# A change to a kernel

A Trainium2 kernel in raw Bass. Each change is traced through the code before it is run; then its result is given, and at the end why.

## The inputs

From the reference program:

~~~python
kernel_name = 'mk_macaron_d1_jaxref_r4_6ff480'
_drawn_inputs = setup_inputs
def setup_inputs(seed: int=0):
    np.random.seed(seed)
    _w = jnp.asarray
    def _L0_attn_setup():
        import jax, jax.numpy as jnp
        import numpy as np
        B, L, D_INNER, D_STATE, DT_RANK = (4, 256, 512, 16, 128)
        key = jax.random.key(seed)
        ks = jax.random.split(key, 4)
        x = jax.random.normal(ks[0], (B, L, D_INNER), dtype=jnp.float32)
        W_x = jax.random.normal(ks[1], (DT_RANK + 2 * D_STATE, D_INNER), dtype=jnp.float32) * 0.02
        W_dt = jax.random.uniform(ks[2], (D_INNER, DT_RANK), dtype=jnp.float32, minval=-0.1, maxval=0.1)
        b_dt = jax.random.normal(ks[3], (D_INNER,), dtype=jnp.float32) * 0.02
        A_log = jnp.log(jnp.tile(jnp.arange(1, D_STATE + 1, dtype=jnp.float32)[None, :], (D_INNER, 1)))
        D_param = jnp.ones((D_INNER,), dtype=jnp.float32)
        return {'x': x, 'W_x': W_x, 'W_dt': W_dt, 'b_dt': b_dt, 'A_log': A_log, 'D_param': D_param}
    _L0_attn_in = _L0_attn_setup()
    def _L0_ffn_setup():
        import jax, jax.numpy as jnp
        import numpy as np
        EPS = 1e-08
        def _quantize(w):
            gamma = jnp.mean(jnp.abs(w))
            return jnp.clip(jnp.round(w / (gamma + EPS)), -1.0, 1.0)
        def _bitlinear(x, w):
            return jnp.matmul(x, _quantize(w).T)
        key = jax.random.key(seed)
        k1, k2, k3, k4 = jax.random.split(key, 4)
        d, h = (512, 1408)
        x = jax.random.normal(k1, (4, 512, d), dtype=jnp.float32)
        w1 = jax.random.normal(k2, (h, d), dtype=jnp.float32)
        w2 = jax.random.normal(k3, (h, d), dtype=jnp.float32)
        w3 = jax.random.normal(k4, (d, h), dtype=jnp.float32)
        return {'x': x, 'w1': w1, 'w2': w2, 'w3': w3}
    _L0_ffn_in = _L0_ffn_setup()
    _d = {'L0_attn_x': _L0_attn_in['x'], 'L0_attn_W_x': _L0_attn_in['W_x'], 'L0_attn_W_dt': _L0_attn_in['W_dt'], 'L0_attn_b_dt': _L0_attn_in['b_dt'], 'L0_attn_A_log': _L0_attn_in['A_log'], 'L0_attn_D_param': _L0_attn_in['D_param'], 'L0_ffn_w1': _L0_ffn_in['w1'], 'L0_ffn_w2': _L0_ffn_in['w2'], 'L0_ffn_w3': _L0_ffn_in['w3']}
    _x0 = _d['L0_attn_x']
    _d['L0_attn_x'] = jax.random.normal(jax.random.fold_in(jax.random.key(seed), 1), (1, 2048, 512), dtype=_x0.dtype)
    del _x0
    return _d
def setup_inputs(seed=0):
    import zlib
    import numpy as np
    out = dict(_drawn_inputs(seed))
    spreads = {'L0_attn_D_param': (1.0, 0.6)}
    factors = {'L0_attn_W_x': 8.0, 'L0_attn_W_dt': 8.0, 'L0_attn_b_dt': 34.483, 'L0_attn_A_log': 8.0}
    for name, (base, spread) in spreads.items():
        noise = np.random.default_rng([zlib.crc32(name.encode()), seed]).standard_normal(out[name].shape)
        drawn = base * np.exp(spread * noise) if base else spread * noise
        out[name] = jnp.asarray(drawn.astype(out[name].dtype))
    for name, factor in factors.items():
        out[name] = (out[name] * factor).astype(out[name].dtype)
    return out
~~~

## The kernel

This version passes the check below. Parts that the changes do not touch are left out, as marked.

~~~python
from contextlib import ExitStack
import concourse.bass as bass
from concourse import mybir
F32 = mybir.dt.float32
F16 = mybir.dt.float16
BF16 = mybir.dt.bfloat16
ALU = mybir.AluOpType
ACT = mybir.ActivationFunctionType
P = 128
T, D, H = 2048, 512, 1408
NS, RANK = 16, 128
KD, KH = D // P, H // P
TC = 256
HR = 4
HID_RING = 8
NC = T // TC
BC = 2 * NS
BC3 = 3 * BC
LN_EPS, Q_EPS = 1e-5, 1e-8
X_SCALE = 32.0
HID_SCALE = 2 * X_SCALE
AT_PE = dict(
# ... lines 23 to 27 left out
AT_ACT = dict(
    gate1=[1, 11, 11, 11, 12, 21, 21, 22, 31, 31, 32],
    hi1=[10, 12, 20, 21, 21, 30, 30, 30, 40, 40, 41],
    gate2=[61, 61, 71, 71, 81, 92, 92, 101, 111, 111, 111],
    hi2=[71, 71, 81, 90, 91, 101, 102, 110, 112, 120, 121], square2=21, std2=50, x_hi2=51, square1=71, std1=82,
    dt_raw=102, z0=111, z1=121, logs=122, square0=131, std0=140, x_hi0=150, d_xln=91, bc_mid=122)
AT_DVE = dict(
    hid1=[10, 21, 21, 22, 23, 30, 30, 32, 41, 41, 43],
    res1=[70, 70],
    hid2=[70, 80, 81, 82, 90, 103, 110, 110, 122, 122, 123],
    res2=[140, 151], centre2=22, recip2=53, norm2=60, centre1=73, recip1=92, norm1=93, centre0=133, recip0=143,
    norm0=150, bc_low=132)
AT_POOL = dict(
    lo1=[10, 11, 11, 21, 30, 30, 30, 40, 40, 40, 40],
    lo2=[70, 71, 81, 90, 101, 110, 120, 120, 121, 121, 121], fold_x2=1, fold_sq2=30, x_lo2=41, softplus=140,
    fold_x0=60, x_lo0=141, bc_rest=120, add_x1=91)
def due(times, now):
    return [n for n, t in enumerate(times) if t == now]
def macaron(nc, xT, w_xT, w_dtT, b_dt, a_log, d_param, w1T, w2T, w3T, outT):
    ctx = ExitStack()
    with ctx:
        ctx.enter_context(nc.allow_non_contiguous_dma(reason="small per-channel parameters"))
        def sb(name, shape, dt=F32):
            return ctx.enter_context(nc.sbuf_tensor(name, shape, dt))
        def pb(name, shape):
            return ctx.enter_context(nc.psum_tensor(name, shape, F32))
        def sem(name):
            return ctx.enter_context(nc.semaphore(name))
        q1 = sb("q1", [P, KD, H], F16)
        q2 = sb("q2", [P, KD, H], F16)
        q3 = sb("q3", [P, KH, D], F16)
        shared = sb("shared", [P, 3 * KD * H])
        w_raw = [shared[:, i * KD * H:(i + 1) * KD * H] for i in range(3)]
        taken = [0]
        def carve(n):
            at = taken[0]
            taken[0] += n * KD * TC
            assert taken[0] <= 3 * KD * H
            return shared[:, at:taken[0]].rearrange("p (n k t) -> p n k t", n=n, k=KD)
        states = carve(HR)
        dbx = carve(2)
        prod = carve(2)
        y = carve(1)
        dt = carve(2)
        u = carve(2)
        x1d = carve(2)
        sp_l = carve(1)[:, 0, :, :]
        last_state = sb("last_state", [P, NS, KD])
        wx = sb("wx", [P, KD, RANK])
        wbc = sb("wbc", [P, KD, BC3])
        wdt = sb("wdt", [P, D])
        a_neg = sb("a_neg", [P, KD, NS])
        bdt = sb("bdt", [P, KD])
        dpar = sb("dpar", [P, KD])
        mean_w = sb("mean_w", [P, P])
        ones = sb("ones", [P, P])
        ident = sb("ident", [P, P])
        sel = sb("sel", [BC3, BC], BF16)
        part_sum = sb("part_sum", [P, 3, KD])
        thr = sb("thr", [P, 3, 2])
# ... lines 88 to 92 left out
        xln = sb("xln", [P, KD, TC])
        x2 = sb("x2", [P, 2, KD, TC])
        centred = [sb(f"centred{i}", [P, KD, TC]) for i in range(3)]
        square = [sb(f"square{i}", [P, KD, TC]) for i in range(3)]
# ... lines 97 to 110 left out
        bc_row = [pb(f"bc_row{i}", [P, 2, TC]) for i in range(2)]
# ... lines 112 to 117 left out
        x_loaded = [sem("x_even_loaded"), sem("x_odd_loaded")]
        x2_free = [sem("x2_even_free"), sem("x2_odd_free")]
        consts_ready, sel_zeroed, sel_step = sem("consts_ready"), sem("sel_zeroed"), sem("sel_step")
        ident_zeroed, ident_ready = sem("ident_zeroed"), sem("ident_ready")
# ... lines 122 to 137 left out
        fold_sq = [sem(f"ln{i}_fold_sq") for i in range(3)]
        up_done, tanh_done, hid_done = sem("up_done"), sem("tanh_done"), sem("hid_done")
        hi_done, lo_done = sem("hid_hi_done"), sem("hid_lo_done")
        down_done, down_read = sem("down_done"), sem("down_read")
        dt_raw_mm, bc_mm = sem("dt_raw_mm"), sem("bc_mm")
        dt_raw_done, bc_step = sem("dt_raw_done"), sem("bc_step")
        z_done, z_read = sem("z_done"), sem("z_read")
        sp_plus1 = sem("sp_plus1")
        sp_exp, sp_w, sp_ln, sp_tail = sem("sp_exp"), sem("sp_w"), sem("sp_ln"), sem("sp_tail")
        u_done, d_xln_done, x1d_done = sem("u_done"), sem("d_xln_done"), sem("x1d_done")
        bc_done, decay_done = sem("bc_row_done"), sem("decay_done")
        dbx_done, scan_done = sem("dbx_done"), sem("scan_done")
        prod_done, y_done = sem("prod_done"), sem("y_done")
        state_saved = sem("state_saved")
        def ffn1_pass(chunk):
            return chunk if isinstance(chunk, int) and chunk < 2 else 2 * (chunk - 1)
        def ffn2_pass(chunk):
            return chunk + NC if isinstance(chunk, int) and chunk >= NC - 2 else 2 * chunk + 3
        def bank_of(which, item):
            return work[(which + item) % 3]
        def which_before(f, which):
            return which if isinstance(f, int) and f in (1, 2 * NC - 1) else 1 - which
        def hid_slot(which, h):
            return (h + which * HID_RING // 2) % HID_RING
        W1_CUT = 5
        W_CUTS = [0, 2, 5, 8, KH]
        W_DVE = [(0, 1), (0, 3)]
        DVE_QUARTERS = [sum(w <= m for w, _ in W_DVE) for m in range(3)]
        ACT_QUARTERS = [KD * (m + 1) - DVE_QUARTERS[m] for m in range(3)]
        def first(c):
            return isinstance(c, int) and c == 0
        def last(c):
            return isinstance(c, int) and c == NC - 1
        def before_last(c):
            return isinstance(c, int) and c == NC - 2
        def scan_all(engine, scan_chunk):
            scan_chunk(0, 0)
            with engine.Fori(0, (NC - 4) // 2) as i:
                for j in range(2):
                    scan_chunk(2 * i + 1 + j, (1 + j) % 2)
            for c in range(NC - 3, NC):
                scan_chunk(c, c % 2)
        def bcast(row):
            return row.unsqueeze(1).to_broadcast([P, KD, TC])
        def softplus_tail(waits, engine, c, par):
            waits.wait_ge(sp_w, c + 1)
            engine.tensor_tensor(sp_t[:, :, :], sp_e[:, :, :], sp_t[:, :, :], ALU.subtract).then_inc(sp_tail, 1)
            waits.wait_ge(sp_tail, 3 * c + 1)
            waits.wait_ge(sp_ln, c + 1)
            engine.tensor_tensor(sp_t[:, :, :], sp_l, sp_t[:, :, :], ALU.add).then_inc(sp_tail, 1)
            waits.wait_ge(sp_tail, 3 * c + 2)
            engine.tensor_tensor(dt[:, par, :, :], dt[:, par, :, :], sp_t[:, :, :], ALU.add).then_inc(sp_tail, 1)
            waits.wait_ge(sp_tail, 3 * c + 3)
            engine.tensor_tensor(u[:, par, :, :], dt[:, par, :, :], xln[:, :, :], ALU.mult).then_inc(u_done, 1)
        def fold(waits, engine, summed, count, dst, src):
            engine.tensor_tensor(dst[:, 0:2, :], src[:, 0:2, :], src[:, 2:4, :], ALU.add).then_inc(summed, 1)
            waits.wait_ge(summed, 2 * count - 1)
            engine.tensor_tensor(dst[:, 0, :], dst[:, 0, :], dst[:, 1, :], ALU.add).then_inc(summed, 1)
        def weights(m, lo, hi):
            if m < 2:
                return ((q1, q2)[m][:, :, lo * P:hi * P],
                        w_raw[m].rearrange("p (k h) -> p k h", k=KD)[:, :, lo * P:hi * P])
            return q3[:, lo:hi, :], w_raw[m].rearrange("p (h d) -> p h d", h=KH)[:, lo:hi, :]
        block = ctx.enter_context(nc.Block())
        @block.sync
        def _(sp):
# ... lines 204 to 207 left out
            def load_x(par, tok):
                nc.sync.dma_start(x_in[:, par, :, :], x_v[:, :, tok]).then_inc(x_loaded[par], 16)
            def load_w(m):
                n_tiles = KD if m < 2 else KH
                width = H if m < 2 else D
                raw = w_raw[m].rearrange("p (k h) -> p k h", k=n_tiles)
                cuts = [n_tiles * q // KD for q in range(KD + 1)]
                for q in range(KD):
                    nc.sync.dma_start(raw[:, cuts[q]:cuts[q + 1], :],
                                      w_v[m][:, cuts[q]:cuts[q + 1], :]).then_inc(w_loaded[m][q], 16)
# ... lines 218 to 229 left out
            def tokens(c):
                return slice(c * TC, (c + 1) * TC) if isinstance(c, int) else bass.ds(c * TC, TC)
            def scan_chunk(c, par):
                if not last(c) and not before_last(c):
                    sp.wait_ge(down_read, 2 if first(c) else 4 * c)
                    load_x(par, tokens(c + 2))
                if not first(c):
                    sp.wait_ge(down_read, 2 * ffn2_pass(c - 1) + 2)
                    store(c - 1, 1 - par)
            def store(c, par):
                nc.sync.dma_start(out_v[:, :, tokens(c)], x2[:, par, :, :]).then_inc(x2_free[par], 16)
            scan_all(sp, scan_chunk)
            for pair in range(2):
                sp.wait_ge(down_read, 2 * ffn2_pass(NC - 1) + pair + 1)
                two = slice(2 * pair, 2 * pair + 2)
                nc.sync.dma_start(out_v[:, two, tokens(NC - 1)], x2[:, (NC - 1) % 2, two, :]).then_inc(x2_free[(NC - 1) % 2], 16)
            sp.wait_ge(x2_free[NC % 2], 8 * NC + 16)
            sp.wait_ge(x2_free[(NC - 1) % 2], 8 * NC + 32)
        @block.tensor
        def _(pe):
            def mm(out, lhsT, rhs, start, stop):
                return nc.tensor.matmul(out, lhsT, rhs, start=start, stop=stop)
            def ln_mean_of(i, count, src, bank=stat):
                if src is None:
                    pe.wait_ge(fold_x[i], 2 * count)
                n = KD if src is not None else 1
                for k in range(n):
                    ins = mm(bank[:, 0, :], mean_w[:, :], (square[i] if src is None else src)[:, k, :], k == 0, k == n - 1)
                ins.then_inc(ln_mean[i], 1)
            def ln_var_of(i, count, folded=False, bank=stat):
                if folded:
                    pe.wait_ge(fold_sq[i], 2 * count)
                else:
                    pe.wait_ge(ln_square[i], count)
                n = 1 if folded else KD
                for j in range(TC // P):
                    for k in range(n):
                        ins = mm(bank[:, 1, j:j + 1], square[i][:, k, j * P:(j + 1) * P], mean_w[:, 0:1], k == 0, k == n - 1)
                ins.then_inc(ln_var[i], 1)
            def ln_spread_of(i, count, bank=stat):
                pe.wait_ge(ln_rstd[i], count)
                for j in range(TC // P):
                    ins = mm(bank[:, 1, j * P:(j + 1) * P], rstd[i][:, j:j + 1].to_broadcast([P, P]), ident[:, :], True, True)
                ins.then_inc(ln_spread[i], 1)
# ... lines 274 to 308 left out
            def project_dt_raw(c):
                pe.wait_ge(ln_out[1], c + 1)
                for k in range(KD):
                    ins = mm(stat[:, 0, :], wx[:, k, :], xln[:, k, :], k == 0, k == KD - 1)
                ins.then_inc(dt_raw_mm, 1)
            def project_bc(c, bank):
                for k in range(KD):
                    ins = mm(bank[0:BC3, 1, :], wbc[:, k, :], xln[:, k, :], k == 0, k == KD - 1)
                ins.then_inc(bc_mm, 1)
# ... lines 318 to 327 left out
            def spread(bank, j, row, par):
                return mm(bc_row[bank][:, j, :], sel[:, row:row + 1].to_broadcast([BC3, P]), bc_parts[:, par, :], True, True)
            def rows(c, s, par):
# ... lines 331 to 335 left out
                if not (isinstance(g, int) and g < 3):
                    pe.wait_ge(prod_done, g - 2)
                if s < NS - 1:
                    ins = spread(s % 2, 0, s + 1, par)
# ... lines 340 to 346 left out
            def gamma_of(m):
                pe.wait_ge(abs_summed_act, ACT_QUARTERS[m])
                pe.wait_ge(abs_summed_dve, DVE_QUARTERS[m])
                if m:
                    pe.wait_ge(thr_step, 3 * m - 2)
                for q in range(KD):
                    ins = mm(gamma_bank[:, 0, m:m + 1], ones[:, :], part_sum[:, m, q:q + 1], q == 0, q == KD - 1)
                ins.then_inc(gamma_summed, 1)
# ... lines 355 to 390 left out
            def beside_scan(c, now):
                if not first(c):
                    if now == AT_PE["mean2"]:
                        if last(c):
                            pe.wait_ge(z_read, KD * NC)
                        else:
                            pe.wait_ge(ln_out[0], c + 2)
                        ln_mean_of(2, c, None)
                    if now == AT_PE["var2"]:
                        ln_var_of(2, c, True)
                    if now == AT_PE["spread2"]:
                        ln_spread_of(2, c)
                if not last(c):
                    if now == AT_PE["mean1"]:
                        pe.wait_ge(down_read, 2 * ffn1_pass(c + 1) + 2)
                        if first(c):
                            pe.wait_ge(z_read, KD)
                        else:
                            pe.wait_ge(ln_out[2], c)
                        ln_mean_of(1, c + 2, x1)
                    if now == AT_PE["var1"]:
                        ln_var_of(1, c + 2)
                    if now == AT_PE["spread1"]:
                        ln_spread_of(1, c + 2)
                    if now == AT_PE["xz"]:
                        project_dt_raw(c + 1)
                        project_bc(c + 1, stat)
                    if now == AT_PE["z0"]:
                        project_dt(c + 1, 0, stat)
                    if now == AT_PE["z1"]:
                        project_dt(c + 1, 1, stat)
                if not last(c) and not before_last(c):
                    if now == AT_PE["mean0"]:
                        pe.wait_ge(z_read, KD * (c + 2))
                        ln_mean_of(0, c + 3, None)
                    if now == AT_PE["var0"]:
                        ln_var_of(0, c + 3)
                    if now == AT_PE["spread0"]:
                        ln_spread_of(0, c + 3)
                if not last(c):
                    for h in due(AT_PE["up1"], now):
                        if h == 0:
                            pe.wait_ge(ln_hi[0], c + 2)
                            pe.wait_ge(ln_lo[0], c + 2)
                        ffn_up(ffn1_pass(c + 1), 0, h)
                    for pair in due(AT_PE["down1"], now):
                        ffn_down(ffn1_pass(c + 1), 0, pair)
                if not first(c):
                    for h in due(AT_PE["up2"], now):
                        if h == 0:
                            pe.wait_ge(ln_hi[2], c)
                            pe.wait_ge(ln_lo[2], c)
                        ffn_up(ffn2_pass(c - 1), 1, h)
                    for pair in due(AT_PE["down2"], now):
                        ffn_down(ffn2_pass(c - 1), 1, pair)
            def scan_chunk(c, par):
                for s in range(NS):
                    if s < NS - 1:
                        rows(c, s + 1, par)
                    elif not last(c):
                        rows(c + 1, 0, 1 - par)
                    for place in range(4):
                        beside_scan(c, 10 * s + place)
            scan_all(pe, scan_chunk)
            pe.wait_ge(dbx_done, NS * NC)
            pe.wait_ge(prod_done, NS * NC - 2)
            spread(0, 1, 2 * NS - 1, (NC - 1) % 2).then_inc(bc_done, 1)
            ln_mean_of(2, NC, None)
# ... lines 459 to 467 left out
        def _(act):
            def ln_square_of(i, count):
                act.wait_ge(ln_centred[i], count)
                nc.scalar.activation(square[i][:, :, :], centred[i][:, :, :], ACT.Square).then_inc(ln_square[i], 1)
            def ln_std_of(i, count, bank=stat):
                act.wait_ge(ln_var[i], count)
                s = 1.0 if i == 1 else 1.0 / X_SCALE
                e = 0 if i == 1 else 1
                nc.scalar.activation(std[i][:, :], bank[:, 1, 0:TC // P], ACT.Sqrt, scale=s * s,
                                     bias=zero_eps[:, e:e + 1]).then_inc(ln_std[i], 1)
            def ln_hi_of(i, count, f):
                act.wait_ge(ln_out[i], count)
                if f is not None:
                    act.wait_ge(up_done, KH * f + KH)
                which = 0 if i == 0 else 1
                nc.scalar.activation(x_hi[:, which, :, :], centred[i][:, :, :], ACT.Copy).then_inc(ln_hi[i], 1)
            def gate(f, which, h):
                if not (isinstance(f, int) and KH * f + h < 3):
                    act.wait_ge(hid_done, KH * f + h - (2 if h > 2 else 0))
                act.wait_ge(up_done, KH * f + h + 1)
                nc.scalar.activation(tanh[:, h % 3, :], bank_of(which, h)[:, 0, :], ACT.Tanh,
                                     scale=0.5 / X_SCALE).then_inc(tanh_done, 1)
            def hidden_hi(f, which, h):
                unit = KH * f + h
                act.wait_ge(hid_done, unit + 1)
                if h == 0 and not (isinstance(f, int) and f == 0):
                    act.wait_ge(down_done, 2 * f)
                nc.scalar.activation(hid_hi[:, h, :], hid[:, hid_slot(which, h), :], ACT.Copy).then_inc(hi_done, 1)
            def read_dt_raw(c):
                act.wait_ge(dt_raw_mm, c + 1)
                if not first(c):
                    act.wait_ge(bc_mm, c + 1)
                nc.scalar.activation(dt_raw[:, :], stat[:, 0, :], ACT.Copy).then_inc(dt_raw_done, 1)
            def read_bc(c, par):
                act.wait_ge(bc_step, 5 * c)
                nc.scalar.activation(bc_rest[:, :], stat[0:BC3, 1, :], ACT.Copy)
                if not (isinstance(c, int) and c < 2):
                    act.wait_ge(bc_done, NS * (c - 1) + 2)
                nc.scalar.activation(bc_parts[:, par, :], stat[0:BC3, 1, :], ACT.Copy).then_inc(bc_step, 1)
            def bc_middle(c, par):
                act.wait_ge(bc_step, 5 * c + 2)
                for r in range(1, 3):
                    rows_of = slice(r * BC, (r + 1) * BC)
                    nc.scalar.activation(bc_parts[rows_of, par, :], bc_rest[rows_of, :], ACT.Copy).then_inc(bc_step, 1)
            def d_times_xln(c, par):
                act.wait_ge(ln_out[1], c + 1)
                if not (isinstance(c, int) and c < 2):
                    act.wait_ge(y_done, NS * (c - 2) + 1)
                for m in range(KD):
                    ins = nc.scalar.activation(x1d[:, par, m, :], xln[:, m, :], ACT.Copy, scale=dpar[:, m:m + 1])
                ins.then_inc(d_xln_done, 1)
            def read_z(c, m, par, bank=stat):
                act.wait_ge(z_done, 2 * c + m // 2 + 1)
                nc.scalar.activation(sp_e[:, m, :], bank[:, m % 2, :], ACT.Abs, bias=bdt[:, m:m + 1])
                nc.scalar.activation(dt[:, par, m, :], bank[:, m % 2, :], ACT.Relu,
                                     bias=bdt[:, m:m + 1]).then_inc(z_read, 1)
            def softplus_logs(c):
                act.wait_ge(z_read, KD * (c + 1))
                nc.scalar.activation(sp_e[:, :, :], sp_e[:, :, :], ACT.Exp, scale=-1.0).then_inc(sp_exp, 1)
                act.wait_ge(sp_exp, c + 1)
                if not first(c):
                    nc.scalar.activation(sp_t[:, :, :], sp_e[:, :, :], ACT.Identity, bias=ones[:, 0:1]).then_inc(sp_plus1, 1)
                    act.wait_ge(sp_plus1, c)
                    nc.scalar.activation(sp_t[:, :, :], sp_t[:, :, :], ACT.Identity, bias=minus_one[:, 0:1]).then_inc(sp_w, 1)
                nc.scalar.activation(sp_l, sp_e[:, :, :], ACT.Ln, bias=ones[:, 0:1]).then_inc(sp_ln, 1)
            def save_state(c, n):
                act.wait_ge(scan_done, KD * (NS * c + n + 1))
                nc.scalar.activation(last_state[:, n, :], states[:, n % HR, :, TC - 1], ACT.Copy).then_inc(state_saved, 1)
            def decays(c, n, par, pair):
                g = NS * c + n
                if n == 0 and pair == 0:
                    act.wait_ge(sp_tail, 3 * (c + 1))
                if not (isinstance(g, int) and g == 0):
                    act.wait_ge(scan_done, KD * (g - 1) + 2 * pair + 2)
                for j in range(2):
                    k = 2 * pair + j
# ... lines 544 to 546 left out
            def sum_abs(m, q):
                n_tiles = KD if m < 2 else KH
                width = H if m < 2 else D
                lo, hi = n_tiles * q // KD * width, n_tiles * (q + 1) // KD * width
                act.wait_ge(w_loaded[m][q], 16)
                dump = (q1, q2, q3)[m][:, :, :].rearrange("p a b -> p (a b)")
                nc.scalar.activation(dump[:, lo:hi], w_raw[m][:, lo:hi], ACT.Abs,
                                     accum_out=part_sum[:, m, q:q + 1]).then_inc(abs_summed_act, 1)
            act.wait_ge(consts_ready, 3)
            ln_square_of(0, 1)
            sum_abs(0, 0)
# ... lines 558 to 573 left out
            ln_std_of(0, 2, ln0_bank)
            act.wait_ge(params_loaded, 16 * 8)
            nc.scalar.activation(a_neg[:, :, :], a_neg[:, :, :], ACT.Exp).then_inc(a_exp, 1)
            act.wait_ge(a_exp, 1)
            nc.scalar.activation(a_neg[:, :, :], a_neg[:, :, :], ACT.Copy, scale=-1.0).then_inc(a_ready, 1)
            act.wait_ge(a_ready, 1)
            for m in range(KD):
                read_z(0, m, 0, stat if m < 2 else z1_bank)
# ... lines 582 to 585 left out
            def beside_scan(c, par, now):
                if not first(c):
                    if now == AT_ACT["std2"]:
                        ln_std_of(2, c)
                    if now == AT_ACT["square2"]:
                        ln_square_of(2, c)
                    if now == AT_ACT["x_hi2"]:
                        ln_hi_of(2, c, None if isinstance(c, int) and c == 1 else ffn2_pass(c - 2))
                if not last(c):
                    if now == AT_ACT["std1"]:
                        ln_std_of(1, c + 2)
                    if now == AT_ACT["square1"]:
                        ln_square_of(1, c + 2)
                    if now == AT_ACT["dt_raw"]:
                        read_dt_raw(c + 1)
                        read_bc(c + 1, 1 - par)
                    if now == AT_ACT["d_xln"]:
                        d_times_xln(c + 1, 1 - par)
                    if now == AT_ACT["bc_mid"]:
                        bc_middle(c + 1, 1 - par)
                    if now == AT_ACT["z0"]:
                        for m in range(2):
                            read_z(c + 1, m, 1 - par)
                    if now == AT_ACT["z1"]:
                        for m in range(2, KD):
                            read_z(c + 1, m, 1 - par)
                    if now == AT_ACT["logs"]:
                        softplus_logs(c + 1)
                if not last(c) and not before_last(c):
                    if now == AT_ACT["square0"]:
                        ln_square_of(0, c + 3)
                    if now == AT_ACT["std0"]:
                        ln_std_of(0, c + 3)
                    if now == AT_ACT["x_hi0"]:
                        ln_hi_of(0, c + 3, ffn1_pass(c + 1))
                if not last(c):
                    for h in due(AT_ACT["gate1"], now):
                        gate(ffn1_pass(c + 1), 0, h)
                    for h in due(AT_ACT["hi1"], now):
                        hidden_hi(ffn1_pass(c + 1), 0, h)
                if not first(c):
                    for h in due(AT_ACT["gate2"], now):
                        gate(ffn2_pass(c - 1), 1, h)
                    for h in due(AT_ACT["hi2"], now):
                        hidden_hi(ffn2_pass(c - 1), 1, h)
            def scan_chunk(c, par):
                for s in range(NS):
                    beside_scan(c, par, 10 * s)
                    for pair in range(2):
                        if s < NS - 1:
                            decays(c, s + 1, par, pair)
                        elif not last(c):
                                decays(c + 1, 0, 1 - par, pair)
                        if pair == 0 and s > 0:
                            save_state(c, s - 1)
                        elif pair == 0 and not first(c):
                            save_state(c - 1, NS - 1)
                        beside_scan(c, par, 10 * s + pair + 1)
# ... lines 644 to 653 left out
        def _(dve):
            def centre(i, count, src, bank=stat):
                dve.wait_ge(ln_mean[i], count)
                nc.vector.tensor_tensor(centred[i][:, :, :], src, bcast(bank[:, 0, :]), ALU.subtract).then_inc(ln_centred[i], 1)
            def invert_std(i, count):
                dve.wait_ge(ln_std[i], count)
                nc.vector.reciprocal(rstd[i][:, :], std[i][:, :]).then_inc(ln_rstd[i], 1)
            def normalise(i, count, out, bank=stat):
                dve.wait_ge(ln_spread[i], count)
                nc.vector.tensor_tensor(out[:, :, :], centred[i][:, :, :], bcast(bank[:, 1, :]), ALU.mult).then_inc(ln_out[i], 1)
            def hidden(f, which, h):
                unit = KH * f + h
# ... lines 666 to 670 left out
                nc.vector.scalar_tensor_tensor(out=hid[:, hid_slot(which, h), :], in0=tanh[:, h % 3, :], scalar=1.0,
                                               in1=bank_of(which, h)[:, 1, :], op0=ALU.add, op1=ALU.mult).then_inc(hid_done, 1)
            def residual(f, which, pair, dst, src):
                dve.wait_ge(down_done, 2 * f + pair + 1)
                two = slice(2 * pair, 2 * pair + 2)
                nc.vector.scalar_tensor_tensor(out=dst[:, two, :], in0=bank_of(which, KH + pair)[:, :, :], scalar=0.5 / HID_SCALE,
                                               in1=src[:, two, :], op0=ALU.mult, op1=ALU.add).then_inc(down_read, 1)
            def bc_low(c, par):
                dve.wait_ge(bc_step, 5 * c + 4)
                nc.vector.tensor_tensor(bc_parts[2 * BC:BC3, par, :], bc_rest[2 * BC:BC3, :], bc_parts[2 * BC:BC3, par, :],
                                        ALU.subtract).then_inc(bc_step, 1)
# ... lines 682 to 691 left out
            def make_first_x1d():
                dve.wait_ge(ln_out[1], 1)
                dve.wait_ge(params_loaded, 16 * 8)
                for m in range(KD):
                    ins = nc.vector.scalar_tensor_tensor(out=x1d[:, 0, m, :], in0=xln[:, m, :], scalar=dpar[:, m:m + 1],
                                                         in1=x1[:, m, :], op0=ALU.mult, op1=ALU.add)
                ins.then_inc(x1d_done, 1)
            def first_softplus_w():
                dve.wait_ge(sp_exp, 1)
                nc.vector.tensor_scalar(sp_t[:, :, :], sp_e[:, :, :], 1.0, -1.0, ALU.add, ALU.add).then_inc(sp_w, 1)
            def times_b(c, n, par):
                g = NS * c + n
                if n == 0:
                    dve.wait_ge(u_done, c + 1)
                dve.wait_ge(bc_done, g + 1)
                if not (isinstance(g, int) and g < 2):
                    dve.wait_ge(scan_done, KD * (g - 1))
                nc.vector.tensor_tensor(dbx[:, n % 2, :, :], u[:, par, :, :], bcast(bc_row[(n + 1) % 2][:, 0, :]),
                                        ALU.mult).then_inc(dbx_done, 1)
            def scans(c, n, pair):
                g = NS * c + n
                dve.wait_ge(dbx_done, g + 1)
                dve.wait_ge(decay_done, 2 * g + pair + 1)
                if pair == 0 and not (isinstance(g, int) and g < HR):
                    dve.wait_ge(state_saved, g - HR + 1)
                for j in range(2):
                    k = 2 * pair + j
                    state = 0.0 if first(c) else last_state[:, n, k:k + 1]
                    nc.vector.tensor_tensor_scan(out=states[:, n % HR, k, :], data0=decay[pair][:, j, :],
                                                 data1=dbx[:, n % 2, k, :], initial=state,
                                                 op0=ALU.mult, op1=ALU.add).then_inc(scan_done, 1)
            def times_c(c, n, par):
                g = NS * c + n
                dve.wait_ge(scan_done, KD * (g + 1))
                dve.wait_ge(bc_done, g + 3)
                if not (isinstance(g, int) and g < 2):
                    dve.wait_ge(y_done, g - 1)
                nc.vector.tensor_tensor(prod[:, n % 2, :, :], states[:, n % HR, :, :], bcast(bc_row[(n + 1) % 2][:, 1, :]),
                                        ALU.mult).then_inc(prod_done, 1)
            nc.vector.memset(mean_w[:, :], 1.0 / D).then_inc(consts_ready, 1)
            nc.vector.memset(ones[:, :], 1.0).then_inc(consts_ready, 1)
            nc.vector.memset(minus_one[:, :], -1.0)
            nc.vector.memset(zero_eps[:, 0:1], LN_EPS)
            nc.vector.memset(zero_eps[:, 1:2], LN_EPS / (X_SCALE * X_SCALE)).then_inc(consts_ready, 1)
            def threshold(m):
                dve.wait_ge(gamma_summed, m + 1)
                nc.vector.tensor_scalar(gam[:, m:m + 1], gamma_bank[:, 0, m:m + 1], 1.0 / (D * H), Q_EPS, ALU.mult, ALU.add).then_inc(thr_step, 1)
                dve.wait_ge(thr_step, 3 * m + 1)
                nc.vector.tensor_scalar(thr[:, m, 0:1], gam[:, m:m + 1], 0.5, None, ALU.mult).then_inc(thr_step, 1)
                nc.vector.tensor_scalar(thr[:, m, 1:2], gam[:, m:m + 1], -0.5, None, ALU.mult).then_inc(thr_step, 1)
                dve.wait_ge(thr_step, 3 * m + 3)
            centre(0, 1, x_in[:, 0, :, :])
            for m, q in W_DVE:
                dve.wait_ge(w_loaded[m][q], 16)
                nc.vector.tensor_reduce(part_sum[:, m, q:q + 1], w_raw[m][:, q * H:(q + 1) * H], mybir.AxisListType.X, ALU.add,
                                        apply_absolute_value=True).then_inc(abs_summed_dve, 1)
            invert_std(0, 1)
            def quantise(m, piece, lo, hi):
                q, w = weights(m, lo, hi)
                if piece < 8:
                    nc.vector.tensor_scalar(q, w, thr[:, m, 1:2], None, ALU.is_lt).then_inc(below_ready, 1)
                    dve.wait_ge(below_ready, piece + 1)
                else:
                    dve.wait_ge(below_pool, piece - 7)
                nc.vector.scalar_tensor_tensor(out=q, in0=w, scalar=thr[:, m, 0:1], in1=q,
# ... lines 757 to 794 left out
            def beside_scan(c, par, now):
                if not first(c):
                    if now == AT_DVE["centre2"]:
                        centre(2, c, x2[:, 1 - par, :, :])
                    if now == AT_DVE["recip2"]:
                        invert_std(2, c)
                    if now == AT_DVE["norm2"]:
                        normalise(2, c, centred[2])
                    for pair in due(AT_DVE["res2"], now):
                        residual(ffn2_pass(c - 1), 1, pair, x2[:, 1 - par, :, :], x2[:, 1 - par, :, :])
                if not last(c):
                    for pair in due(AT_DVE["res1"], now):
                        if pair == 0:
                            dve.wait_ge(x1d_done, c + 1)
                        residual(ffn1_pass(c + 1), 0, pair, x1, x_in[:, 1 - par, :, :])
                    if now == AT_DVE["centre1"]:
                        centre(1, c + 2, x1[:, :, :])
                    if now == AT_DVE["recip1"]:
                        invert_std(1, c + 2)
                    if now == AT_DVE["bc_low"]:
                        bc_low(c + 1, 1 - par)
                    if now == AT_DVE["norm1"]:
                        normalise(1, c + 2, xln)
                if not last(c) and not before_last(c):
                    if now == AT_DVE["centre0"]:
                        centre(0, c + 3, x_in[:, par, :, :])
                    if now == AT_DVE["recip0"]:
                        invert_std(0, c + 3)
                    if now == AT_DVE["norm0"]:
                        normalise(0, c + 3, centred[0])
                if not last(c):
                    for h in due(AT_DVE["hid1"], now):
                        hidden(ffn1_pass(c + 1), 0, h)
                if not first(c):
                    for h in due(AT_DVE["hid2"], now):
                        hidden(ffn2_pass(c - 1), 1, h)
            def scan_chunk(c, par):
                for s in range(NS):
                    beside_scan(c, par, 10 * s)
                    scans(c, s, 0)
                    beside_scan(c, par, 10 * s + 1)
                    if s > 0:
                        times_c(c, s - 1, par)
                    elif not first(c):
                        times_c(c - 1, NS - 1, 1 - par)
                    beside_scan(c, par, 10 * s + 2)
                    if s < NS - 1:
                        times_b(c, s + 1, par)
                    elif not last(c):
                        times_b(c + 1, 0, 1 - par)
                    beside_scan(c, par, 10 * s + 3)
                    scans(c, s, 1)
            scan_all(dve, scan_chunk)
            times_c(NC - 1, NS - 1, (NC - 1) % 2)
            dve.wait_ge(x2_free[(NC - 1) % 2], 8 * (NC - 2) + 16)
            dve.wait_ge(y_done, NS * NC - 1)
            dve.wait_ge(prod_done, NS * NC)
            nc.vector.tensor_tensor(x2[:, (NC - 1) % 2, :, :], y[:, 0, :, :], prod[:, (NS - 1) % 2, :, :], ALU.add).then_inc(y_done, 1)
            dve.wait_ge(y_done, NS * NC)
            fold(dve, nc.vector, fold_x[2], NC, square[2], x2[:, (NC - 1) % 2, :, :])
            centre(2, NC, x2[:, (NC - 1) % 2, :, :])
            dve.wait_ge(ln_square[2], NC)
            fold(dve, nc.vector, fold_sq[2], NC, square[2], square[2])
            invert_std(2, NC)
            normalise(2, NC, centred[2])
            dve.wait_ge(ln_hi[2], NC)
            nc.vector.tensor_tensor(x_lo[:, 1, :, :], centred[2][:, :, :], x_hi[:, 1, :, :], ALU.subtract).then_inc(ln_lo[2], 1)
            for h in range(KH):
                hidden(ffn2_pass(NC - 1), 1, h)
            for pair in range(2):
                residual(ffn2_pass(NC - 1), 1, pair, x2[:, (NC - 1) % 2, :, :], x2[:, (NC - 1) % 2, :, :])
        @block.gpsimd
        def _(pool):
            def ln_lo_of(i, count, f):
                pool.wait_ge(ln_hi[i], count)
                which = 0 if i == 0 else 1
                nc.gpsimd.tensor_tensor(x_lo[:, which, :, :], centred[i][:, :, :], x_hi[:, which, :, :],
                                        ALU.subtract).then_inc(ln_lo[i], 1)
            def hidden_lo(f, which, h):
                unit = KH * f + h
                pool.wait_ge(hi_done, unit + 1)
                nc.gpsimd.tensor_tensor(hid_lo[:, h, :], hid[:, hid_slot(which, h), :], hid_hi[:, h, :], ALU.subtract).then_inc(lo_done, 1)
            def fold_squares(i, count):
                pool.wait_ge(ln_square[i], count)
                fold(pool, nc.gpsimd, fold_sq[i], count, square[i], square[i])
            def add_y(c, n, par):
                g = NS * c + n
                if n == 0:
                    pool.wait_ge(x1d_done, c + 1)
                elif n == NS - 1:
                    pool.wait_ge(x2_free[par], 8 * (c - par) + 16)
                if not (isinstance(g, int) and g == 0):
                    pool.wait_ge(y_done, g)
                pool.wait_ge(prod_done, g + 1)
                nc.gpsimd.tensor_tensor(x2[:, par, :, :] if n == NS - 1 else y[:, 0, :, :],
                                        x1d[:, par, :, :] if n == 0 else y[:, 0, :, :],
                                        prod[:, n % 2, :, :], ALU.add).then_inc(y_done, 1)
            for par in range(2):
                nc.gpsimd.memset(x2[:, par, 0, 0:1], 0.0).then_inc(x2_free[par], 16)
            nc.gpsimd.memset(sel[:, :], 0.0).then_inc(sel_zeroed, 1)
            pool.wait_ge(sel_zeroed, 1)
            for r in range(3):
                nc.gpsimd.affine_select(out=sel[:, :], in_=sel[:, :], compare_op=ALU.not_equal, fill=1.0,
                                        base=-r * BC, pattern=[[-1, BC]], channel_multiplier=1).then_inc(sel_step, 1)
                pool.wait_ge(sel_step, r + 1)
            nc.gpsimd.memset(ident[:, :], 0.0).then_inc(ident_zeroed, 1)
            pool.wait_ge(ident_zeroed, 1)
            nc.gpsimd.affine_select(out=ident[:, :], in_=ident[:, :], compare_op=ALU.not_equal, fill=1.0,
                                    base=0, pattern=[[-1, P]], channel_multiplier=1).then_inc(ident_ready, 1)
            pool.sem_inc(fold_x[0], 2)
            pool.sem_inc(fold_sq[0], 2)
            ln_lo_of(0, 1, None)
            for h in range(2):
                hidden_lo(0, 0, h)
            pool.wait_ge(thr_step, 9)
            for i in range(2):
                q, w = weights(2, W_CUTS[2 + i], W_CUTS[3 + i])
                nc.gpsimd.tensor_scalar(q, w, thr[:, 2, 1:2], None, ALU.is_lt).then_inc(below_pool, 1)
                for h in range(2 * i + 2, 2 * i + 4):
                    hidden_lo(0, 0, h)
            for h in range(6, KH):
                hidden_lo(0, 0, h)
            pool.wait_ge(ln_var[0], 1)
            pool.wait_ge(x_loaded[1], 16)
            fold(pool, nc.gpsimd, fold_x[0], 2, square[0], x_in[:, 1, :, :])
            fold_squares(0, 2)
            ln_lo_of(0, 2, 0)
            def beside_scan(c, par, now):
                if not first(c):
                    if now == AT_POOL["fold_x2"]:
                        pool.wait_ge(y_done, NS * c)
                        fold(pool, nc.gpsimd, fold_x[2], c, square[2], x2[:, 1 - par, :, :])
                    if now == AT_POOL["fold_sq2"]:
                        fold_squares(2, c)
                    if now == AT_POOL["x_lo2"]:
                        ln_lo_of(2, c, None)
                if not last(c) and now == AT_POOL["bc_rest"]:
                    pool.wait_ge(bc_step, 5 * c + 6)
                    nc.gpsimd.tensor_tensor(bc_rest[:, :], bc_rest[:, :], bc_parts[:, 1 - par, :], ALU.subtract).then_inc(bc_step, 1)
                if not last(c) and now == AT_POOL["add_x1"]:
                    pool.wait_ge(d_xln_done, c + 1)
                    nc.gpsimd.tensor_tensor(x1d[:, 1 - par, :, :], x1d[:, 1 - par, :, :], x1[:, :, :], ALU.add).then_inc(x1d_done, 1)
                if not last(c) and now == AT_POOL["softplus"]:
                    softplus_tail(pool, nc.gpsimd, c + 1, 1 - par)
                if not last(c) and not before_last(c):
                    if now == AT_POOL["fold_x0"]:
                        pool.wait_ge(x_loaded[par], 8 * (c + 2 - par) + 16)
                        fold(pool, nc.gpsimd, fold_x[0], c + 3, square[0], x_in[:, par, :, :])
                    if now == AT_POOL["x_lo0"]:
                        ln_lo_of(0, c + 3, None)
                if not last(c):
                    for h in due(AT_POOL["lo1"], now):
                        hidden_lo(ffn1_pass(c + 1), 0, h)
                if not first(c):
                    for h in due(AT_POOL["lo2"], now):
                        hidden_lo(ffn2_pass(c - 1), 1, h)
            def scan_chunk(c, par):
                for s in range(NS):
                    beside_scan(c, par, 10 * s)
                    if s > 0:
                        add_y(c, s - 1, par)
                    elif not first(c):
                        add_y(c - 1, NS - 1, 1 - par)
                    beside_scan(c, par, 10 * s + 1)
            scan_all(pool, scan_chunk)
            for h in range(KH):
                hidden_lo(ffn2_pass(NC - 1), 1, h)
def kernel(L0_attn_x, L0_attn_W_x, L0_attn_W_dt, L0_attn_b_dt, L0_attn_A_log, L0_attn_D_param,
           L0_ffn_w1, L0_ffn_w2, L0_ffn_w3):
    import numpy as np
    import concourse.bacc as bacc
    from concourse.bass_utils import run_bass_kernel_spmd
    def laid(a):
        return np.ascontiguousarray(a)
    arrays = {
        "xT": laid(np.asarray(L0_attn_x)[0].T),
        "w_xT": laid(np.asarray(L0_attn_W_x).T),
        "w_dtT": laid(np.asarray(L0_attn_W_dt).T),
        "b_dt": laid(L0_attn_b_dt),
        "a_log": laid(L0_attn_A_log),
        "d_param": laid(L0_attn_D_param),
        "w1T": laid(np.asarray(L0_ffn_w1).T),
        "w2T": laid(np.asarray(L0_ffn_w2).T),
        "w3T": laid(np.asarray(L0_ffn_w3).T),
    }
    nc = bacc.Bacc("TRN2", target_bir_lowering=False, num_devices=1)
    args = [nc.dram_tensor(name, a.shape, mybir.dt.from_np(a.dtype), kind="ExternalInput").ap()
            for name, a in arrays.items()]
    out = nc.dram_tensor("outT", (D, T), F32, kind="ExternalOutput").ap()
    macaron(nc, *args, out)
    r = run_bass_kernel_spmd(nc, [arrays], core_ids=[0])
    return laid(np.asarray(r.results[0]["outT"]).T).reshape(1, T, D)
~~~

## The check

Each version is built for the chip and then run in the instruction-level simulator with its race detector on. The run must end, and the outputs must be finite and agree with the reference within bounds. A version can fail by a data race, a semaphore race, a deadlock, NaN or inf, wrong values, a read of memory that it has not written, or a refusal by the build. The simulator fills memory that was never written with NaN and refuses most reads of bytes that still belong to an earlier tile.

## Change 1, to the kernel above

~~~diff
--- before.py
+++ after.py
@@ -39,7 +39,7 @@
     norm0=150, bc_low=132)
 AT_POOL = dict(
     lo1=[10, 11, 11, 21, 30, 30, 30, 40, 40, 40, 40],
-    lo2=[70, 71, 81, 90, 101, 110, 120, 120, 121, 121, 121], fold_x2=1, fold_sq2=30, x_lo2=41, softplus=140,
+    lo2=[70, 71, 81, 90, 101, 110, 120, 120, 121, 121, 121], fold_x2=11, sum_up=11, fold_sq2=30, x_lo2=41, softplus=140,
     fold_x0=60, x_lo0=141, bc_rest=120, add_x1=91)
 def due(times, now):
     return [n for n, t in enumerate(times) if t == now]
@@ -66,12 +66,14 @@
             return shared[:, at:taken[0]].rearrange("p (n k t) -> p n k t", n=n, k=KD)
         states = carve(HR)
         dbx = carve(2)
-        prod = carve(2)
+        prod_low = carve(2)
         y = carve(1)
         dt = carve(2)
         u = carve(2)
         x1d = carve(2)
         sp_l = carve(1)[:, 0, :, :]
+        prod_high = sb("prod_high", [P, 2, KD, TC])
+        prod = [prod_low[:, 0], prod_low[:, 1], prod_high[:, 0], prod_high[:, 1]]
         last_state = sb("last_state", [P, NS, KD])
         wx = sb("wx", [P, KD, RANK])
         wbc = sb("wbc", [P, KD, BC3])
@@ -147,7 +149,8 @@
         u_done, d_xln_done, x1d_done = sem("u_done"), sem("d_xln_done"), sem("x1d_done")
         bc_done, decay_done = sem("bc_row_done"), sem("decay_done")
         dbx_done, scan_done = sem("dbx_done"), sem("scan_done")
-        prod_done, y_done = sem("prod_done"), sem("y_done")
+        prod_done, x2_done = sem("prod_done"), sem("x2_done")
+        even_added, odd_added = sem("even_prods_added"), sem("odd_prods_added")
         state_saved = sem("state_saved")
         def ffn1_pass(chunk):
             return chunk if isinstance(chunk, int) and chunk < 2 else 2 * (chunk - 1)
@@ -512,7 +515,7 @@
             def d_times_xln(c, par):
                 act.wait_ge(ln_out[1], c + 1)
                 if not (isinstance(c, int) and c < 2):
-                    act.wait_ge(y_done, NS * (c - 2) + 1)
+                    act.wait_ge(x2_done, c - 1)
                 for m in range(KD):
                     ins = nc.scalar.activation(x1d[:, par, m, :], xln[:, m, :], ACT.Copy, scale=dpar[:, m:m + 1])
                 ins.then_inc(d_xln_done, 1)
@@ -720,13 +723,20 @@
                     nc.vector.tensor_tensor_scan(out=states[:, n % HR, k, :], data0=decay[pair][:, j, :],
                                                  data1=dbx[:, n % 2, k, :], initial=state,
                                                  op0=ALU.mult, op1=ALU.add).then_inc(scan_done, 1)
+            def odds_before(c, n):
+                return (NS // 2 - 1) * c + (n - 1) // 2 if n > 0 else (NS // 2 - 1) * c
             def times_c(c, n, par):
                 g = NS * c + n
                 dve.wait_ge(scan_done, KD * (g + 1))
                 dve.wait_ge(bc_done, g + 3)
-                if not (isinstance(g, int) and g < 2):
-                    dve.wait_ge(y_done, g - 1)
-                nc.vector.tensor_tensor(prod[:, n % 2, :, :], states[:, n % HR, :, :], bcast(bc_row[(n + 1) % 2][:, 1, :]),
+                if n == 1:
+                    if not first(c):
+                        dve.wait_ge(x2_done, c)
+                elif n % 2 == 0 and not (isinstance(g, int) and g < 4):
+                    dve.wait_ge(even_added, 16 * (NS // 2 * c + n // 2 - 1))
+                elif not (isinstance(g, int) and g < 8):
+                    dve.wait_ge(odd_added, 16 * odds_before(c, n - 2))
+                nc.vector.tensor_tensor(y[:, 0, :, :] if n == 1 else prod[n % 4], states[:, n % HR, :, :], bcast(bc_row[(n + 1) % 2][:, 1, :]),
                                         ALU.mult).then_inc(prod_done, 1)
             nc.vector.memset(mean_w[:, :], 1.0 / D).then_inc(consts_ready, 1)
             nc.vector.memset(ones[:, :], 1.0).then_inc(consts_ready, 1)
@@ -847,10 +857,10 @@
             scan_all(dve, scan_chunk)
             times_c(NC - 1, NS - 1, (NC - 1) % 2)
             dve.wait_ge(x2_free[(NC - 1) % 2], 8 * (NC - 2) + 16)
-            dve.wait_ge(y_done, NS * NC - 1)
-            dve.wait_ge(prod_done, NS * NC)
-            nc.vector.tensor_tensor(x2[:, (NC - 1) % 2, :, :], y[:, 0, :, :], prod[:, (NS - 1) % 2, :, :], ALU.add).then_inc(y_done, 1)
-            dve.wait_ge(y_done, NS * NC)
+            dve.wait_ge(even_added, 16 * (NS // 2) * NC)
+            dve.wait_ge(odd_added, 16 * (NS // 2 - 1) * NC)
+            nc.vector.tensor_tensor(x2[:, (NC - 1) % 2, :, :], y[:, 0, :, :], x1d[:, (NC - 1) % 2, :, :], ALU.add).then_inc(x2_done, 1)
+            dve.wait_ge(x2_done, NC)
             fold(dve, nc.vector, fold_x[2], NC, square[2], x2[:, (NC - 1) % 2, :, :])
             centre(2, NC, x2[:, (NC - 1) % 2, :, :])
             dve.wait_ge(ln_square[2], NC)
@@ -877,18 +887,26 @@
             def fold_squares(i, count):
                 pool.wait_ge(ln_square[i], count)
                 fold(pool, nc.gpsimd, fold_sq[i], count, square[i], square[i])
-            def add_y(c, n, par):
-                g = NS * c + n
-                if n == 0:
-                    pool.wait_ge(x1d_done, c + 1)
-                elif n == NS - 1:
-                    pool.wait_ge(x2_free[par], 8 * (c - par) + 16)
-                if not (isinstance(g, int) and g == 0):
-                    pool.wait_ge(y_done, g)
-                pool.wait_ge(prod_done, g + 1)
-                nc.gpsimd.tensor_tensor(x2[:, par, :, :] if n == NS - 1 else y[:, 0, :, :],
-                                        x1d[:, par, :, :] if n == 0 else y[:, 0, :, :],
-                                        prod[:, n % 2, :, :], ALU.add).then_inc(y_done, 1)
+            def add_prod(c, n, par):
+                if n % 2 == 0:
+                    count = NS // 2 * c + n // 2
+                    if n == 0:
+                        pool.wait_ge(x1d_done, c + 1)
+                    else:
+                        pool.wait_ge(even_added, 16 * count)
+                    pool.wait_ge(prod_done, NS * c + n + 1)
+                    nc.gpsimd.dma_start(x1d[:, par, :, :], prod[n % 4], accum_op=ALU.add).then_inc(even_added, 16)
+                elif n > 1:
+                    count = (NS // 2 - 1) * c + n // 2 - 1
+                    if n > 3:
+                        pool.wait_ge(odd_added, 16 * count)
+                    pool.wait_ge(prod_done, NS * c + n + 1)
+                    nc.gpsimd.dma_start(y[:, 0, :, :], prod[n % 4], accum_op=ALU.add).then_inc(odd_added, 16)
+            def sum_up(c, par):
+                pool.wait_ge(x2_free[par], 8 * (c - par) + 16)
+                pool.wait_ge(even_added, 16 * (NS // 2) * (c + 1))
+                pool.wait_ge(odd_added, 16 * (NS // 2 - 1) * (c + 1))
+                nc.gpsimd.tensor_tensor(x2[:, par, :, :], x1d[:, par, :, :], y[:, 0, :, :], ALU.add).then_inc(x2_done, 1)
             for par in range(2):
                 nc.gpsimd.memset(x2[:, par, 0, 0:1], 0.0).then_inc(x2_free[par], 16)
             nc.gpsimd.memset(sel[:, :], 0.0).then_inc(sel_zeroed, 1)
@@ -921,8 +939,10 @@
             ln_lo_of(0, 2, 0)
             def beside_scan(c, par, now):
                 if not first(c):
+                    if now == AT_POOL["sum_up"]:
+                        sum_up(c - 1, 1 - par)
                     if now == AT_POOL["fold_x2"]:
-                        pool.wait_ge(y_done, NS * c)
+                        pool.wait_ge(x2_done, c)
                         fold(pool, nc.gpsimd, fold_x[2], c, square[2], x2[:, 1 - par, :, :])
                     if now == AT_POOL["fold_sq2"]:
                         fold_squares(2, c)
@@ -952,11 +972,12 @@
                 for s in range(NS):
                     beside_scan(c, par, 10 * s)
                     if s > 0:
-                        add_y(c, s - 1, par)
+                        add_prod(c, s - 1, par)
                     elif not first(c):
-                        add_y(c - 1, NS - 1, 1 - par)
+                        add_prod(c - 1, NS - 1, 1 - par)
                     beside_scan(c, par, 10 * s + 1)
             scan_all(pool, scan_chunk)
+            add_prod(NC - 1, NS - 1, (NC - 1) % 2)
             for h in range(KH):
                 hidden_lo(ffn2_pass(NC - 1), 1, h)
 def kernel(L0_attn_x, L0_attn_W_x, L0_attn_W_dt, L0_attn_b_dt, L0_attn_A_log, L0_attn_D_param,
~~~

### Trace

1. The diff, hunk by hunk.
   - `AT_POOL`: `fold_x2` moves from 1 to 11, and `sum_up=11` is new.
   - Buffers: `prod` becomes four `[P, KD, TC]` views, two in `shared` and two in the new `prod_high` (8192 bytes per partition).
   - Semaphores: `y_done` goes; `x2_done`, `even_added` and `odd_added` come.
   - `d_times_xln`: the wait is now on `x2_done`.
   - `times_c`: new waits, slot `n % 4`, and n = 1 writes `y`.
   - DVE tail: waits on both DMA counters and adds `y` and `x1d`.
   - Pool: `add_y` becomes `add_prod` (accumulating DMAs) plus `sum_up`.
   - Pool loop: `sum_up(c - 1)` at 11, `fold_x2` waits on `x2_done`, and a last `add_prod` follows the scan.

2. Space. The carves still total 4+2+2+1+2+2+2+1 = 16 units of 4096 bytes, 65536 of 67584, so the assert holds. `prod_high` adds 8192 bytes outside. Declarations in lines 88 to 92 and 97 to 110 are left out, so the total cannot be formed and decides nothing.

3. Operands. `prod[n % 4]`, `x1d[:, par, :, :]` and `y[:, 0, :, :]` are all fp32 `[P, 4, 256]`. The accumulate is issued from GpSimd, which the Trainium skill's page "DMA: Bandwidth & Descriptors" names as the only issuer for it. Source and destination are SBUF, with no cast. Each destination element is named once. Legal.

4. The hand-over of `x1d`. `d_times_xln(c)` waits for `x2_done >= c - 1`; `sum_up(c - 2)` makes that value and is the last reader of `x1d[par]`. For c = 2 this is 1, made by `sum_up(0)`. The integer guard skips c = 0 and 1. `add_prod(c, 0)` waits for `x1d_done >= c + 1`, so the base value precedes the first accumulate. Within a chunk, n = 2 waits for `even_added >= 16 * (8c + 1)`, and so on to n = 14, so accumulates into one `x1d` half are serial. Closed.

5. The hand-over of `y`. `times_c(c, 1)` waits for `x2_done >= c`, made by `sum_up(c - 1)`, the last reader. The n = 3 DMA waits for `prod_done >= 16c + 4`, which covers the n = 1 write. Its count is `7c + 3 // 2 - 1 = 7c`; n = 5 gives 7c + 1, n = 15 gives 7c + 6. Each odd DMA from n = 5 waits for its predecessor. n = 3 has no `odd_added` wait, but `sum_up(c - 1)` at 11 already made Pool wait for `16 * 7 * c`. The odd chain is serial.

6. Are the even slots safe for reuse? Even n uses slot 0 (n = 0, 4, 8, 12) or slot 2 (n = 2, 6, 10, 14). In chunk 0, n = 0 and 2 are first uses and skip the wait through `g < 4`. n = 4 waits for `16 * (0 + 2 - 1) = 16`, the n = 0 DMA. n = 6 waits for 32, the n = 2 DMA. The even guard matches the depth.

7. Are the odd slots safe for reuse? n = 1 writes `y`, so the slots run: n = 3 to `prod[3]`, n = 5 to `prod[1]`, n = 7 to `prod[3]`, n = 9 to `prod[1]`. The guard is `elif not (isinstance(g, int) and g < 8)`. In chunk 0, g = n is an integer:
   - n = 3: first use of `prod[3]`; no wait needed.
   - n = 5: first use of `prod[1]`; no wait needed.
   - n = 7: g = 7 < 8, so no wait, yet `prod[3]` is the source of the n = 3 DMA.
   - n = 9: `odds_before(0, 7) = 3`, wait for 48; covers DMAs 3, 5 and 7.

   So `times_c(0, 7)` overwrites `prod[3]` with no direct wait on the DMA that reads it.

8. Does some other path order that DMA's completion before `times_c(0, 7)`? Its completion is visible through `odd_added >= 16`.
   - DVE: before n = 7 no `times_c` in chunk 0 waits on `odd_added`. n = 6 waits for `even_added >= 32`, the DMAs of n = 0 and 2, issued before n = 3's.
   - Pool: `add_prod(0, 5)` waits for `odd_added >= 16` at s = 6, after `beside_scan(0, par, 60)` has issued `fold_x0`. From there until DVE's s = 8, Pool issues the n = 5 and n = 6 DMAs. DVE first uses n = 5's completion at n = 9, and n = 6's (value 64) at n = 10: `16 * (5 - 1) = 64`. `lo2` is off in chunk 0, and `lo1` ended at 40. `add_x1` is at 91.
   - `prod_done` and `scan_done` are DVE's own; `bc_done` comes from PE, which in the printed lines waits on nothing made by an odd DMA. `hidden` is partly left out, but its chunk 0 calls in `hid1` end at 43, before Pool's odd wait. Parts of `rows` and `decays` are unseen and no printed Pool signal after that wait could reach them in time.

   Pool's issue of later DMAs does not show DVE that DMA 3 has completed. The read of `prod[3]` by DMA (0, 3) and the write by DVE at n = 7 are therefore unordered: a write-after-read race.

9. Later chunks, same slot. For n = 7 with c >= 1, g is symbolic or at least 8, so the wait is `16 * (7c + 2)`, which covers DMA n = 3. n = 3 waits for `16 * 7c`, covering n = 15 before it. The hole is only in chunk 0.

10. Does the even counter stay unambiguous across a chunk edge? `add_prod(c, 0)` waits only for `x1d_done` and `prod_done >= 16c + 1`. `times_c(c, 0)` waited for `16 * (8c - 1)`, the n = 12 DMA, not n = 14. Pool issues (c, 0) at s = 1 before `beside_scan(c, par, 11)` runs `sum_up(c - 1)`, which waits for `even_added >= 128c`. At c = 1, DMAs (0, 14) and (1, 0) may both be in flight from base 112; either can supply the increments to 128. The same skill page warns of exactly this for two DMAs sharing a semaphore. `times_c(c, 2)` waits for the same 128c. This is a semaphore race, first met in chunk 1.

11. The tail. DVE waits for `16 * 64 = 1024` and `16 * 56 = 896`; Pool's added `add_prod(7, 15)` supplies the last odd DMA. `x2_done` reaches 7 by `sum_up(6)` and 8 by DVE, so `wait_ge(x2_done, NC)` is met. No cycle appears: `sum_up(c - 1)` needs `times_c(c, 0)`, while the `x2_done` wait starts at `times_c(c, 1)`.

12. Weighing. Two ordering faults remain. The first met is in chunk 0: DVE rewrites `prod[3]` at n = 7 under a guard two states too wide, unordered with the accumulate DMA that reads it. The `even_added` ambiguity follows at chunk 1. Elapsed time would probably hide both in the values, but a detector that goes by ordering should report them. The forecast is a data race, with a semaphore race the next likeliest report.

Verdict before the run: it fails with a data race (chance of passing: 6 in 100).

### Result

The version failed with a data race.

~~~text
RaceCondition: Single-core race (core 0)
WRITE(prod_high) without proper synchronization with prior op READ(prod_high) that updates odd_prods_added to 16, but this WRITE only waited on odd_prods_added >= 0. The prior op is SDMA packets on SWDGE queue 0 (qPoolDynamic) engines 0,1,2,3,4,5,6,7,8,9,10,11,12,13,14,15 (#2 on engine 0).
Prior Instruction I-9935 :  PL DMACopy wait:S[prod_done]>=4 out=[dt.float32@shared_set+8192:[[16896, 128], [1, 1024]]] in=[dt.float32@prod_high_set+1024:[[2048, 128], [1, 1024]]] queue=qPoolDynamic mode=Copy oob_is_err=True cce_op=AluOpType.add single_packet=False ant_dge_precooked=False  update:S[odd_prods_added]+=16
Current Instruction I-7152 : DVE TensorTensor wait:S[bc_row_done]>=10 out=[dt.float32@prod_high_set+1024:[[2048, 128], [1, 1024]]] in=[dt.float32@shared_set+3072:[[16896, 128], [1, 1024]], dt.float32@bc_row0_set+256:[[512, 128], [0, 4], [1, 256]]] op=AluOpType.mult  update:S[prod_done]++1
~~~

## Trying a fix

Step 7 found it: the WRITE of prod_high at +1024 is times_c(0, 7) on prod[3], with bc_done >= 10; the READ, prod_done >= 4, is the n = 3 DMA. Guard g < 8 skipped the odd_added wait. Step 10's even_added edge needs its wait too.

~~~diff
--- before.py
+++ after.py
@@ -735,5 +735,5 @@
                 elif n % 2 == 0 and not (isinstance(g, int) and g < 4):
                     dve.wait_ge(even_added, 16 * (NS // 2 * c + n // 2 - 1))
-                elif not (isinstance(g, int) and g < 8):
+                elif not (isinstance(g, int) and g < 6):
                     dve.wait_ge(odd_added, 16 * odds_before(c, n - 2))
                 nc.vector.tensor_tensor(y[:, 0, :, :] if n == 1 else prod[n % 4], states[:, n % HR, :, :], bcast(bc_row[(n + 1) % 2][:, 1, :]),
@@ -893,5 +893,5 @@
                     if n == 0:
                         pool.wait_ge(x1d_done, c + 1)
-                    else:
+                    if n > 0 or not first(c):
                         pool.wait_ge(even_added, 16 * count)
                     pool.wait_ge(prod_done, NS * c + n + 1)
~~~

With g < 6, n = 7 waits for 32, past DMAs 3 and 5; n = 3 and 5 remain first uses. DMA (c, 0) now waits for 128c, so it cannot supply increments that sum_up(c - 1) counts. Both waits need only DMAs already issued or due before DVE's step, so no cycle is seen. Space is unchanged. Left-out PE lines, with fold_x2 now at 11, remain the main risk. Chance of passing: 88 in 100.

The patched version passed the check.

The run confirms that the patched version passes the check; it was not run on a chip. The guard now exempts only first uses, and DMA (c, 0) joins a serial chain, so the patch cures the fault. It gives up the overlap of DMAs (c - 1, 14) and (c, 0). No run tested the `even_added` hunk alone, so its need rests on the code. At n = 7 a wait for 16 would already cover DMA 3.

## Why change 1 failed

The rule is the one on the Trainium skill's DMA page: only the full completion count shows that a DMA has finished. A start-up guard may therefore exempt a slot's first use, but a reuse only where something else already orders it after the slot's last reader.

Before the change, Pool's `add_y` read `prod[:, n % 2]`, and `times_c` waited for `y_done >= g - 1` under `g < 2`, which matched depth 2.

The second fault, found by reading, has its own rule. A DMA increment that a wait does not count must come after the wait or after the increments that it counts. DMA (c, 0) came after neither for the wait on 128c. Before the change, Pool waited for each `y_done` value before its own next increment.

Nothing printed in the failing version orders the `prod[3]` pair on a chip either. The DMA has about four scan states to finish, so whether bytes would really be spoiled is unclear (not run).

The trace in hindsight. Steps 7 and 8 decided it, and the pair forecast is the pair named.

Step 12's "a guard two states too wide" fits the bound, 8 in place of 6. Among the odd states only n = 7 is wrongly exempt.

Step 8 leaned on left-out parts of `rows`, `decays` and `hidden`; the message settles that nothing there ordered the pair.

Step 10's shared count on `even_added` was never reported by a run: the failing version stopped in chunk 0, and the patched version already has the wait that closes it. The patched version's pass also bears out step 11, which saw no cycle.

To carry over. When a ring is deepened and one iteration is diverted from it, list each slot's first use and first reuse, and check that the start-up guard exempts only first uses, or reuses that another wait already orders. Here the reader is a DMA, and a wait for its full completion count orders the reuse. Check also, across the chunk edge, that each DMA increment that a wait does not count comes after that wait or after the increments that it counts; a serial chain is one way to get this.
